# A change to a kernel

A Trainium2 kernel in raw Bass. Each change is traced through the code before it is run; then its result is given, and at the end why.

## The inputs

From the reference program:

~~~python
kernel_name = 'mk_adj_ffn_d2_adj_r2_b71f40'
~~~

The reference program's inputs, by name, type and shape:

~~~text
x: float32 [32, 256, 128]
adj: float32 [32, 256, 256]
L0_gnn_w_se: float32 [3, 128]
L0_gnn_b_se: float32 [3]
L0_gnn_conv1_w: float32 [128, 128, 1]
L0_gnn_bn1_g: float32 [128]
L0_gnn_bn1_b: float32 [128]
L0_gnn_bn1_m: float32 [128]
L0_gnn_bn1_v: float32 [128]
L0_gnn_conv2_w: float32 [128, 128, 17]
L0_gnn_bn2_g: float32 [128]
L0_gnn_bn2_b: float32 [128]
L0_gnn_bn2_m: float32 [128]
L0_gnn_bn2_v: float32 [128]
L0_gnn_w_msg: float32 [128, 128]
L0_gnn_b_msg: float32 [128]
L0_gnn_w_ih: float32 [384, 256]
L0_gnn_b_ih: float32 [384]
L0_gnn_w_hh: float32 [384, 128]
L0_gnn_b_hh: float32 [384]
L0_ffn_W_in: float32 [128, 644]
L0_ffn_conv_w: float32 [384, 4]
L0_ffn_conv_b: float32 [384]
L0_ffn_dt_bias: float32 [4]
L0_ffn_A_log: float32 [4]
L0_ffn_D: float32 [4]
L0_ffn_norm_w: float32 [256]
L0_ffn_W_out: float32 [256, 128]
L0_ffn_W_lin: float32 [128, 128]
L0_ffn_b_lin: float32 [128]
L1_gnn_weight: float32 [128, 128]
L1_gnn_bias: float32 [128]
L1_ffn_router_w: float32 [8, 128]
L1_ffn_w1: float32 [8, 341, 128]
L1_ffn_w2: float32 [8, 128, 341]
L1_ffn_w3: float32 [8, 341, 128]
~~~

## The kernel

This version passes the check below. Parts that the changes do not touch are left out, as marked.

~~~python
from contextlib import ExitStack
import concourse.bass as bass
from concourse import mybir
F32 = mybir.dt.float32
F32R = mybir.dt.float32r
ACT = mybir.ActivationFunctionType
ALU = mybir.AluOpType
AX = mybir.AxisListType
P = 128
BS = 32
N = 256
T = 4
G = 2
S = T * P
STEPS = BS * N // S
NT = STEPS * T
EPS = 1e-5
# ... lines 18 to 20 left out
    def back(self, lag):
        q = self.p - lag
        return Step(self.u + q // self.mod, q % self.mod, self.steps, self.mod)
    def live(self):
        return not isinstance(self.t, int) or 0 <= self.t < self.steps
def run_steps(eng, body, lags, steps=STEPS, mod=2):
    head = lags // mod + 1
    for t in range(mod * head):
        body(Step(t // mod, t % mod, steps, mod))
    with eng.Fori(head, steps // mod) as u:
        for p in range(mod):
            body(Step(u, p, steps, mod))
    for t in range(steps, steps + lags):
        body(Step(t // mod, t % mod, steps, mod))
def need(eng, sem, count):
    if isinstance(count, int) and count <= 0:
        return
    eng.wait_ge(sem, count)
def hold(eng, sem, count):
    need(eng, sem, count)
    if not isinstance(count, int):
        eng.nop(nofuse=True)
class Pair:
    def __init__(self, hi, lo):
        self.hi, self.lo = hi, lo
# ... lines 46 to 48 left out
    pe.matmul(out, lhsT.hi, rhs.hi, start=start, stop=False)
    pe.matmul(out, lhsT.hi, rhs.lo, start=False, stop=False)
    return pe.matmul(out, lhsT.lo, rhs.hi, start=False, stop=stop)
class Phase:
# ... lines 53 to 58 left out
    def sb(self, name, shape, dt=F32):
        return self.ctx.enter_context(self.nc.sbuf_tensor(self.name + name, shape, dt))
    def pair(self, name, shape):
        return Pair(self.sb(name + "_hi", shape, F32R), self.sb(name + "_lo", shape, F32R))
    def psum(self, name, shape):
        return self.ctx.enter_context(self.nc.psum_tensor(self.name + name, shape, F32))
    def sem(self, name):
        self.sems.append(self.nc.alloc_semaphore(name=self.name + name))
        return self.sems[-1]
def column(v):
    return v.rearrange("(p a) -> p a", a=1)
def spread(v, parts=P):
    return bass.AP(v.tensor, v.offset, [[0, parts]] + list(v.ap))
# ... lines 72 to 87 left out
def gnn_phase(nc, x_dram, adjT_dram, adj_dram, w, X, deg, eye):
    TAPS = 17
# ... lines 90 to 92 left out
    MS = M + EVEN - 1
# ... lines 94 to 97 left out
    with ExitStack() as ctx:
        ph = Phase(nc, ctx, "g_")
        sb, pair, sem = ph.sb, ph.pair, ph.sem
# ... lines 101 to 110 left out
        vecs = sb("vecs", [P, 14])
# ... lines 112 to 115 left out
        minus_half = sb("minus_half", [P, 4])
# ... lines 117 to 125 left out
        xs = pair("xs", [P, 2, S])
# ... lines 127 to 129 left out
        hs = pair("hs", [P, G, MS])
# ... lines 131 to 167 left out
        p_z = ph.psum("p_z", [P, S])
# ... lines 169 to 171 left out
        consts = sem("consts")
# ... lines 173 to 189 left out
        ghn_done, gh_ready, r_done, z_done, n_done = (sem(s) for s in ("ghn_done", "gh_ready", "r_done", "z_done", "n_done"))
        tr_ready, tz_ready, rg_ready, u_ready, tn_ready, d_ready, g_ready, hT_ready = (
            sem(s) for s in ("tr_ready", "tz_ready", "rg_ready", "u_ready", "tn_ready", "d_ready", "g_ready", "hT_ready"))
        back_done, x_updated = sem("back_done"), sem("x_updated")
        weights = [(w_lr, w["w_lr"]), (conv1, w["conv1T"]), (w_msg, w["w_msgT"]), (conv2, w["conv2T"]), (w_hh, w["w_hhT"]), (w_ih, w["w_ihT"])]
        FIRST, CONV2 = 3, 3
        stages = [sb(f"stage{k}", [P, dst.hi.shape[1]]) for k, (dst, _) in enumerate(weights)]
        w_in = [sem(f"w_in{k}") for k in range(len(weights))]
# ... lines 198 to 202 left out
            def body(s):
                if s.live():
                    hold(sp, mv_done, T * (s.t - 1))
                    sp.dma_start(X[:, bass.ts(s.t, T), :], x_dram[bass.ts(s.t, T)].rearrange("t p d -> p t d")).then_inc(x_in[s.p], 16)
                    hold(sp, masked, s.t - 1)
                    sp.dma_start(adjT[:, s.p], adjT_dram[bass.ts(s.t, G)].rearrange("g (a m) n -> m g a n", m=P)).then_inc(adj_in[s.p], 16)
                    hold(sp, deg_done, T * (s.t - 1))
                    sp.dma_start(adj[:, s.p], adj_dram[bass.ts(s.t, G)].rearrange("g (a n) m -> n (g a) m", n=P)).then_inc(rows_in[s.p], 16)
                if isinstance(s.t, int) and s.t == 0:
                    sp.dma_start(b_msg[:], spread(w["b_msg"])).then_inc(loaded, 16)
# ... lines 213 to 243 left out
            def body(s):
                a, b = s.back(1), s.back(2)
                if s.live():
                    layer_norm_rstd(pool, s, mv, veps, minus_half, rstd, mv_done, veps_done, rstd_done, xn_ready)
                if a.live():
                    need(pool, t1_ready, a.t + 1)
                    hold(pool, left_ready, a.t)
                    pool.tensor_scalar(t2[:], t1[:], lr_cols[:, 1:2], lr_cols[:, 2:3], ALU.mult, ALU.add).then_inc(t2_ready, 1)
                    pool.wait_ge(t2_ready, a.t + 1)
                    pool.tensor_tensor(q[:], t1[:], t2[:], ALU.mult).then_inc(q_ready, 1)
                    pool.wait_ge(h1_hi_f, 2 * (a.t + 1))
                    pool.tensor_tensor(hsf[:], h1f[:, 1, :, 0:MS], h1f[:, 0, :, 1:1 + MS], ALU.add).then_inc(hs_ready, 1)
                    pool.wait_ge(hs_hi, a.t + 1)
                    need(pool, conv2_done, 2 * a.t)
                    pool.tensor_tensor(hs.lo[:], hsf[:], hs.hi[:].bitcast(F32), ALU.subtract).then_inc(hs_split, 1)
                if b.live():
                    pool.wait_ge(tn_ready, b.t + 1)
                    need(pool, g_ready, b.t)
                    pool.tensor_tensor(xd[:], xf[:, b.p], tn[:], ALU.subtract).then_inc(d_ready, 1)
# ... lines 263 to 430 left out
        def _(pe):
            pe.wait_ge(w_split_first, FIRST)
            pe.wait_ge(bn_ready, 11)
            def body(s):
# ... lines 435 to 506 left out
            run_steps(pe, body, 2)
HEADS = 4
HD = 64
DI = HEADS * HD
# ... lines 511 to 524 stand in the diff
def dt_phase(nc, w, X, XT, table, deg, dinv, next_weights, cum_dram, eye):
    PAIR = 2 * T
    PAIRS = NT // PAIR
    COLS = NT * HEADS
    with ExitStack() as ctx:
        ph = Phase(nc, ctx, "t_")
        sb, sem = ph.sb, ph.sem
        w_dt = sb("w_dt", [P, HEADS])
        b_lin = sb("b_lin", [P, P])
        dt_bias, A_log, A_neg = (sb(s, [P, HEADS]) for s in ("dt_bias", "A_log", "A_neg"))
        upper, ones = sb("upper", [P, P]), sb("ones", [P, P])
        minus_half = sb("minus_half", [P, PAIR])
        eps = sb("eps", [P, 1])
# ... lines 538 to 542 left out
        cum, total = sb("cum", flat), sb("total", flat)
# ... lines 544 to 547 left out
        p_cum, p_total = ph.psum("p_cum", flat), ph.psum("p_total", flat)
# ... lines 549 to 553 left out
        def live(k):
            return 0 <= k < PAIRS
        @block.sync
        def _(sp):
# ... lines 558 to 564 left out
            rows = cum_dram.rearrange("h (c t p) -> c t h p", c=2, p=P)
# ... lines 566 to 571 left out
        def _(pool):
# ... lines 573 to 577 left out
            for k in range(PAIRS + 1):
# ... lines 579 to 585 left out
                if live(b):
# ... lines 587 to 589 left out
                    xt = X[:, b * PAIR:(b + 1) * PAIR, :]
                    pool.tensor_tensor(xt, xt, bb, ALU.add).then_inc(q["biased"], 1)
        @block.scalar
        def _(act):
            act.preload_act_table_set("natural_log_exp_and_others")
            act.wait_ge(q["consts"], 3)
            act.activation(logs[:], deg[:], ACT.Ln, bias=eps[:, 0:1]).then_inc(q["logs_done"], 1)
            act.wait_ge(q["logs_done"], 1)
            act.activation(rough[:], logs[:], ACT.Exp, scale=-0.5).then_inc(q["rough_done"], 1)
            act.wait_ge(q["loaded"], 16 * 5)
            act.activation(A_neg[:], A_log[:], ACT.Exp).then_inc(q["A_ready"], 1)
            for k in range(PAIRS):
                for h in range(2):
                    act.wait_ge(q["xT_done"], 2 * k + h + 1)
                    act.activation(XT[:, (2 * k + h) * S:(2 * k + h + 1) * S], p_xT[k % 2][:, h], ACT.Copy).then_inc(q["XT_ready"], 1)
            act.wait_ge(q["u_ready"], 1)
            act.activation(absu[:], u[:], ACT.Abs).then_inc(q["e_ready"], 1)
            act.wait_ge(q["e_ready"], 1)
            act.activation(e[:], absu[:], ACT.Exp, scale=-1.0).then_inc(q["e_ready"], 1)
# ... lines 609 to 615 stand in the diff
            act.activation(turned[:], p_turned[:], ACT.Copy).then_inc(q["turned_ready"], 1)
        @block.vector
        def _(dve):
            for k in range(PAIRS + 1):
                a = k - 1
                if live(k):
                    need(dve, q["rstd_done"], k - 1)
                    for j in range(PAIR):
                        dve.bn_stats(stats[:, k % 2, j, :], X[:, k * PAIR + j, :]).then_inc(q["stats_done"], 1)
# ... lines 625 to 627 left out
                if live(a):
                    need(dve, q["xT_done"], 2 * (a - 1))
                    dve.wait_ge(q["rstd_done"], a + 1)
                    for j in range(PAIR):
                        dve.tensor_scalar(xn[:, a % 2, j, :], X[:, a * PAIR + j, :], mv[:, a % 2, j, 0:1], rstd[:, a % 2, j:j + 1],
                                          ALU.subtract, ALU.mult).then_inc(q["xn_ready"], 1)
                if k == 2:
                    dve.wait_ge(q["rough_done"], 1)
                    dve.wait_ge(q["consts"], 3)
                    dve.scalar_tensor_tensor(out=vr[:], in0=deg[:], scalar=EPS, in1=rough[:], op0=ALU.add, op1=ALU.mult).then_inc(q["chain"], 1)
# ... lines 638 to 646 left out
            dve.tensor_tensor(u[:], p_dt[:], per_head(dt_bias[:]), ALU.add).then_inc(q["u_ready"], 1)
            dve.wait_ge(q["e_ready"], 3)
            dve.wait_ge(q["u_ready"], 1)
            dve.scalar_tensor_tensor(out=dt[:], in0=u[:], scalar=0.0, in1=l[:], op0=ALU.max, op1=ALU.add).then_inc(q["dt_ready"], 1)
            dve.wait_ge(q["dt_ready"], 1)
# ... lines 652 to 662 stand in the diff
                b = s - 1
                if s < STEPS:
                    k, h = divmod(s, 2)
                    pe.wait_ge(q["xn_ready"], T * (s + 1))
# ... lines 667 to 670 left out
                if b >= 0:
                    if b == 0:
                        pe.wait_ge(q["loaded"], 16 * 5)
                        pe.wait_ge(q["consts"], 3)
                    pe.wait_ge(q["XT_ready"], b + 1)
                    for j in range(T):
                        t = b * T + j
                        last = pe.matmul(p_dt[:, t], XT[:, t * P:(t + 1) * P], w_dt[:], start=True, stop=True)
                    last.then_inc(q["dt_done"], 1)
# ... lines 680 to 974 stand in the diff
TOPK = 2
H = 341
HP = H + 1
CH = [(0, P), (P, P), (2 * P, H - 2 * P)]
PASS = NT + EX
SLOTS = TOPK * PASS
REGION = PASS * P
# ... lines 982 to 985 left out
RES, XN, ROW = 0, P + 4, 2 * P + 4
# ... lines 987 to 989 left out
        return Pair(*(ctx.enter_context(nc.sbuf_tensor(f"{name}_{part}", shape, F32R)) for part in ("hi", "lo")))
    w2 = ctx.enter_context(nc.sbuf_tensor("w2", [P, len(CH), EX, P], F32))
    return pair("w1", [P, EX, HP]), pair("w3", [P, EX, HP]), w2
def dispatch_phase(nc, w, X, dinv, rows, source, words, pad_at, nothing, experts, adjT_dram, sorted_dram, eye):
    ADJ = 5
    XS, AGG, OUT = 1, 2, 3
# ... lines 996 to 999 left out
    PICK, DEST = TAKE, TAKE + 1
    SETS = STEPS + OUT
    KE = TOPK * EX
    END = STEPS + DEST + 1
    w1, w3, w2 = experts
    with ExitStack() as ctx:
        ph = Phase(nc, ctx, "c_")
        sb, sem = ph.sb, ph.sem
        weight, bias = sb("weight", [P, P]), sb("bias", [P, P])
        router, rev = sb("router", [P, EX]), sb("rev", [P, EX])
        before, ones = sb("before", [P, P]), sb("ones", [P, P])
# ... lines 1011 to 1020 left out
        scale, shift = sb("scale", [P, 2, 2, T]), sb("shift", [P, 2, 2, T])
        eps = sb("eps", [P, 1])
        xs = sb("xs", [P, 2, T, P])
# ... lines 1024 to 1050 left out
        weights = [(w["w1T"], w1), (w["w3T"], w3)]
        raw = [wk.lo[:, :, 0:H].bitcast(F32) for _, wk in weights]
        W_STEP = (4, 6)
        def live(s):
            return 0 <= s < STEPS
# ... lines 1056 to 1343 left out
        ph = Phase(nc, ctx, "e_")
        sb, pair, sem = ph.sb, ph.pair, ph.sem
        w1, w3, w2 = experts
        xg = sb("xg", [P, XG, ROW])
        xT = pair("xT", [P, D3, P])
# ... lines 1349 to 1358 left out
        def live(t):
            return 0 <= t < TICKS and t % (PASS + DRAIN) < PASS
# ... lines 1361 to 1475 left out
def build(nc, ins, out_dram, scratch):
    with ExitStack() as ctx:
        X = ctx.enter_context(nc.sbuf_tensor("x_tokens", [P, NT, P], F32))
        eye = ctx.enter_context(nc.sbuf_tensor("eye", [P, P], F32))
        deg, dinv = (ctx.enter_context(nc.sbuf_tensor(name, [P, NT], F32)) for name in ("deg", "dinv"))
        eye_in = ctx.enter_context(nc.semaphore("eye_in"))
        x_dram = ins["x"].rearrange("b (t p) d -> (b t) p d", p=P)
        with nc.Block() as block:
            @block.sync
            def _(sp):
                sp.dma_start(eye[:], ins["eye"]).then_inc(eye_in, 16)
                sp.wait_ge(eye_in, 16)
# ... lines 1488 to 1494 stand in the diff
        pad_at = ctx.enter_context(nc.sbuf_tensor("pad_at", [P, TOPK * EX], I32))
        nothing = ctx.enter_context(nc.sbuf_tensor("nothing", [P, ROW], F32))
        source = ctx.enter_context(nc.sbuf_tensor("source", [P, TOPK, PASS], I32))
        words = ctx.enter_context(nc.sbuf_tensor("words", [P, TOPK, PASS // QUAD], I32))
        rows = ctx.enter_context(nc.sbuf_tensor("rows", [P, NT, ROW], F32))
# ... lines 1500 to 1503 left out
def kernel(x, adj, L0_gnn_w_se, L0_gnn_b_se, L0_gnn_conv1_w, L0_gnn_bn1_g, L0_gnn_bn1_b, L0_gnn_bn1_m, L0_gnn_bn1_v,
# ... lines 1505 to 1511 left out
    def lay(a, *order):
        a = np.asarray(a)
        return np.ascontiguousarray(a.transpose(*order) if order else a)
    lr_const, w_lr = np.zeros((64, 4), np.float32), np.zeros((P, 64), np.float32)
    w_seT, b_se = np.asarray(L0_gnn_w_se).T, np.asarray(L0_gnn_b_se)
    for copy, (left_low, right_low) in enumerate(((0.0, 0.0), (0.0, -1.0), (-1.0, 0.0))):
        for base, low, forms in ((0, left_low, (("s", 0.0, 2.0), ("s", -1.0, 0.0), ("one", 0.0, -1.0))),
                                 (32, right_low, (("s", 0.0, 1.0), ("one", 0.0, 1.0), ("s", 1.0, 0.0)))):
            for form, (of, slope, offset) in enumerate(forms):
                rows = slice(base + 9 * copy + 3 * form, base + 9 * copy + 3 * form + 3)
                lr_const[rows] = np.stack([b_se if of == "s" else np.ones(3), *(np.full(3, v) for v in (slope, offset, low))], axis=1)
                w_lr[:, rows] = w_seT if of == "s" else 0.0
    arrays = {
# ... lines 1525 to 1534 left out
        "w1T": lay(L1_ffn_w1, 2, 0, 1).reshape(P, -1), "w3T": lay(L1_ffn_w3, 2, 0, 1).reshape(P, -1),
        "w2T": lay(L1_ffn_w2, 2, 0, 1).reshape(H, -1), "routerT": lay(L1_ffn_router_w, 1, 0),
        "rev8": np.arange(EX, 0, -1, dtype=np.float32), "before": np.triu(np.ones((P, P), np.float32), 1),
        "slot_no": np.arange(PASS, dtype=np.float32),
        "bases": np.tile(np.arange(EX, dtype=np.float32) * REGION, TOPK),
# ... lines 1540 to 1546 stand in the diff
        "mask": np.concatenate([np.triu(np.ones((P, P), np.float32)), np.ones((P, P), np.float32), np.triu(np.ones((P, P), np.float32))], axis=1),
    }
    nc = bacc.Bacc("TRN2", target_bir_lowering=False, num_devices=1)
    ins = {name: nc.dram_tensor(f"in_{name}", a.shape, F32, kind="ExternalInput").ap() for name, a in arrays.items()}
    out = nc.dram_tensor("out", (BS, N, P), F32, kind="ExternalOutput").ap()
    scratch = {"cum": nc.dram_tensor("cum_scratch", (HEADS, BS * N), F32, kind="Internal").ap(),
               "sorted0": nc.dram_tensor("sorted0_scratch", (ROWS, ROW), F32, kind="Internal").ap(),
               "sorted1": nc.dram_tensor("sorted1_scratch", (ROWS, ROW), F32, kind="Internal").ap()}
# ... lines 1555 to 1557 left out
~~~

## The check

Each version is built for the chip and then run in the instruction-level simulator with its race detector on. The run must end, and the outputs must be finite and agree with the reference within bounds. A version can fail by a data race, a semaphore race, a deadlock, NaN or inf, wrong values, a read of memory that it has not written, or a refusal by the build. The simulator fills memory that was never written with NaN and refuses most reads of bytes that still belong to an earlier tile.

## Change 1, to the kernel above

~~~diff
--- before.py
+++ after.py
@@ -511,14 +511,14 @@
 DS = 64
 XBC = DI + 2 * DS
 TAPS = 4
-HALF_DT, CUM, OFF = 0, 1, 2
+DT, NEG_CUM = 0, 1
 def mamba_weights(nc, ctx, w):
     shapes = {
         "w_in": ([P, DI + XBC], w["W_in_zx"]),
         "w_outT": ([P, DI], w["W_outT"]),
         "w_lin": ([P, P], w["W_lin"]),
         "vecs": ([P, 3 * TAPS + 3 + 2], w["mamba_vecs"]),
-        "half_D": ([P, HEADS], spread(w["D"])),
+        "D": ([P, 2], w["D"]),
         "mask": ([P, 3 * P], w["mask"]),
     }
     return {name: (ctx.enter_context(nc.sbuf_tensor("m_" + name, shape, F32)), src) for name, (shape, src) in shapes.items()}
@@ -609,7 +609,7 @@
             act.wait_ge(q["e_ready"], 2)
             act.activation(l[:], e[:], ACT.Ln, bias=1.0).then_inc(q["e_ready"], 1)
             act.wait_ge(q["dt_ready"], 1)
-            act.activation(table[:, :, HALF_DT], dt[:], ACT.Copy, scale=0.5).then_inc(q["table_ready"], 1)
+            act.activation(table[:, :, DT], dt[:], ACT.Copy).then_inc(q["table_ready"], 1)
             act.wait_ge(q["cum_done"], 2)
             act.activation(total[:], p_total[:], ACT.Copy).then_inc(q["total_ready"], 1)
             act.wait_ge(q["turned_done"], 1)
@@ -652,11 +652,11 @@
             dve.wait_ge(q["A_ready"], 2)
             dve.tensor_tensor(dA[:], dt[:], per_head(A_neg[:]), ALU.mult).then_inc(q["dA_ready"], 1)
             dve.wait_ge(q["cum_done"], 1)
-            dve.tensor_copy(cum[:], p_cum[:]).then_inc(q["cum_ready"], 1)
-            dve.tensor_copy(table[:, :, CUM], p_cum[:]).then_inc(q["table_ready"], 1)
+            dve.tensor_copy(cum[:, 0:NT:2], p_cum[:, 0:NT:2]).then_inc(q["cum_ready"], 1)
             dve.wait_ge(q["total_ready"], 1)
-            dve.wait_ge(q["cum_ready"], 1)
-            dve.tensor_tensor(table[:, :, OFF], total[:], cum[:], ALU.subtract).then_inc(q["table_ready"], 1)
+            dve.tensor_tensor(cum[:, 1:NT:2], p_cum[:, 1:NT:2], total[:, 0:NT:2], ALU.add).then_inc(q["cum_ready"], 1)
+            dve.wait_ge(q["cum_ready"], 2)
+            dve.tensor_scalar(table[:, :, NEG_CUM], cum[:], -1.0, None, ALU.mult).then_inc(q["table_ready"], 1)
         @block.tensor
         def _(pe):
             for s in range(STEPS + 1):
@@ -680,295 +680,227 @@
             pe.wait_ge(q["dA_ready"], 1)
             pe.matmul(p_cum[:], upper[:], dA[:], start=True, stop=True).then_inc(q["cum_done"], 1)
             pe.matmul(p_total[:], ones[:], dA[:], start=True, stop=True).then_inc(q["cum_done"], 1)
-            pe.wait_ge(q["cum_ready"], 1)
+            pe.wait_ge(q["cum_ready"], 2)
             for c in range(2):
                 half = cum[:, c * (NT // 2):(c + 1) * (NT // 2)].rearrange("p t h -> p (t h)")
                 last = pe.transpose(p_turned[:, c], half, eye[:])
             last.then_inc(q["turned_done"], 1)
 def mamba_phase(nc, weights, X, XT, table, cum_dram, eye):
-    CHUNKS = (1, 2, 0)
+    SILU, DEC, W_LAG, Y_LAG, GATED, OUT = 1, 1, 2, 2, 3, 4
     NB = 3 * P
     with ExitStack() as ctx:
         ph = Phase(nc, ctx, "m_")
         sb, sem = ph.sb, ph.sem
-        w_in, w_outT, w_lin, vecs, half_D, mask = (weights[name][0] for name in ("w_in", "w_outT", "w_lin", "vecs", "half_D", "mask"))
+        w_in, w_outT, w_lin, vecs, D, mask = (weights[name][0] for name in ("w_in", "w_outT", "w_lin", "vecs", "D", "mask"))
         w_out = sb("w_out", [P, 2, P])
-        minus_half = sb("minus_half", [P, T])
-        xT = sb("xT", [P, 2, S])
+        minus_half, ones, eps = sb("minus_half", [P, T]), sb("ones", [P, 1]), sb("eps", [P, 1])
         cum = sb("cum", [P, 2, HEADS, S])
-        tab = sb("tab", [P, 2, T, 3, HEADS])
-        xp = sb("xp", [P, 3, G, TAPS - 1 + N])
         c_ = sb("c", [P, 2, 3, G, N])
-        xs = sb("xs", [P, 2, S])
-        BC = sb("BC", [P, 2, S])
-        Ct = sb("Ct", [DS, S])
-        xh = sb("xh", [P, T, DI])
+        xs = sb("xs", [P, 3, 2, S])
+        zs = sb("zs", [P, 4, 2, S])
+        Bt, Ct = sb("Bt", [DS, 2, S]), sb("Ct", [DS, 2, S])
         xdt = sb("xdt", [P, 2, T, DI])
-        xD = sb("xD", [P, 2, T, DI])
-        Gm = sb("Gm", [P, G, NB])
+        Gm = sb("Gm", [P, 2, G, NB])
         dec = sb("dec", [P, G, HEADS, NB])
         W = sb("W", [P, 2, G, HEADS, NB])
-        zz = sb("zz", [P, 2, T, DI])
-        y1 = sb("y1", [P, T, DI])
-        y2 = sb("y2", [P, 2, T, DI])
-        sq = sb("sq", [P, DI])
-        ss, ms, rs = sb("ss", [P, T]), sb("ms", [P, T]), sb("rs", [P, T])
-        half_rs = sb("half_rs", [P, 2, T])
-        yT = sb("yT", [P, 2, S])
-        p_x0 = ph.psum("p_x0", [P, S])
-        p_x12 = ph.psum("p_x12", [P, 2, S])
-        p_z = ph.psum("p_z", [P, T, DI])
-        p_xh = ph.psum("p_xh", [P, T, DI])
+        y1 = sb("y1", [P, 2, S])
+        y2 = sb("y2", [P, 2, 2, S])
+        sq = sb("sq", [P, 2, S])
+        ms, rs = sb("ms", [P, 2, T]), sb("rs", [P, 2, T])
+        p_x = ph.psum("p_x", [P, 3, S])
+        p_zY = ph.psum("p_zY", [P, 2, S])
+        p_hG = ph.psum("p_hG", [P, 2, S])
         p_o = ph.psum("p_o", [P, S])
-        p_yT = p_xh[:].rearrange("p t d -> p (t d)").rearrange("p (c n) -> p c n", c=2)
-        p_Y = p_x12[:].rearrange("p a b -> p (a b)").rearrange("p (t d) -> p t d", t=T)
-        p_G = (p_o[:, 0:NB], p_x0[:, 0:NB])
-        p_x = (p_x0[:], p_x12[:, 0, :], p_x12[:, 1, :])
-        names = ("Ct_ready consts w2_done w2_ready tab_ready x_done x_taken taps tanh_ready silu_ready z_done tz_ready "
-                 "zz_ready xh_done xh_ready xdt_ready xD_ready G_done Gm_ready diag_ready off_ready dec_ready W_ready Y_done "
-                 "y1_ready y2_ready ss_ready ms_ready rs_ready hrs_ready yT_done yT_ready out_done x_updated")
+        p_xh = p_hG[:].rearrange("p a b -> p (a b)").rearrange("p (t d) -> p t d", t=T)
+        p_ss = p_zY[:, 0, 0:T]
+        names = ("consts w2_done w2_ready x_done first_tap taps z_done zs_ready xs_ready B_ready C_ready xh_done xdt_ready G_done Gm_ready "
+                 "clamped dec_ready W_ready Y_done y1_ready y2_ready sq_ready ss_done ms_ready rs_ready out_done x_updated")
         q = {s: sem(s) for s in names.split()}
-        xT_in, cum_in = ([sem(f"{name}_in{p}") for p in range(2)] for name in ("xT", "cum"))
+        cum_in = [sem(f"cum_in{p}") for p in range(2)]
         block = ctx.enter_context(nc.Block())
+        END = STEPS + OUT
+        def live(s):
+            return 0 <= s < STEPS
         @block.sync
         def _(sp):
-            def body(s):
-                if s.live():
-                    hold(sp, q["z_done"], s.t - 1)
-                    hold(sp, q["diag_ready"], 16 * (s.t - 1))
-                    hold(sp, q["off_ready"], 8 * (s.t - 1))
-                    sp.dma_start(xT[:, s.p], XT[:, bass.ts(s.t, S)]).then_inc(xT_in[s.p], 16)
-                    src = cum_dram[:, bass.ts(s.t, S)]
-                    sp.dma_start(cum[:, s.p], src.partition_broadcast(P)).then_inc(cum_in[s.p], 16)
-            run_steps(sp, body, 1)
+            for s in range(STEPS):
+                need(sp, q["dec_ready"], 16 * (s - 1))
+                sp.dma_start(cum[:, s % 2], cum_dram[:, s * S:(s + 1) * S].partition_broadcast(P)).then_inc(cum_in[s % 2], 16)
         @block.gpsimd
         def _(pool):
             pool.memset(minus_half[:], -0.5).then_inc(q["consts"], 1)
-            pool.memset(xp[:], 0.0).then_inc(q["consts"], 1)
-            pool.tensor_scalar(half_D[:], half_D[:], 0.5, None, ALU.mult).then_inc(q["consts"], 1)
+            pool.memset(ones[:], 1.0).then_inc(q["consts"], 1)
+            pool.memset(eps[:], EPS).then_inc(q["consts"], 1)
             pool.wait_ge(q["consts"], 3)
-            def body(s):
-                m, y = s.back(1), s.back(3)
-                if s.live():
-                    hold(pool, q["dec_ready"], s.t - 1)
-                    hold(pool, q["xdt_ready"], s.t - 1)
-                    pool.tensor_copy(tab[:, s.p], table[:, bass.ts(s.t, T)]).then_inc(q["tab_ready"], 1)
-                if y.live():
-                    need(pool, q["zz_ready"], y.t + 1)
-                    need(pool, q["yT_done"], y.t - 1)
-                    need(pool, q["y1_ready"], y.t + 1)
-                    pool.tensor_tensor(y2[:, y.p], y1[:], zz[:, y.p], ALU.mult).then_inc(q["y2_ready"], 1)
-                if m.live():
-                    need(pool, q["Y_done"], m.t - 1)
-                    need(pool, q["tab_ready"], m.t + 1)
-                    need(pool, q["xh_ready"], m.t + 1)
-                    xh4 = xh[:].rearrange("p t (h d) -> p t h d", h=HEADS)
-                    half_dt = tab[:, m.p, :, HALF_DT, :].rearrange("p t (h a) -> p t h a", a=1).broadcast_to([P, T, HEADS, HD])
-                    pool.tensor_tensor(xdt[:, m.p].rearrange("p t (h d) -> p t h d", h=HEADS), xh4, half_dt, ALU.mult).then_inc(q["xdt_ready"], 1)
-                    need(pool, q["y1_ready"], m.t - 1)
-                    for j in range(T):
-                        hD = half_D[:].rearrange("p (h a) -> p h a", a=1).broadcast_to([P, HEADS, HD])
-                        pool.tensor_tensor(xD[:, m.p, j].rearrange("p (h d) -> p h d", h=HEADS), xh4[:, j], hD, ALU.mult).then_inc(q["xD_ready"], 1)
-                    need(pool, q["dec_ready"], m.t + 1)
-                    need(pool, q["Gm_ready"], 2 * (m.t + 1))
-                    g1 = Gm[:, 1].rearrange("p (a n) -> p a n", a=1).broadcast_to([P, HEADS, NB])
-                    pool.tensor_tensor(W[:, m.p, 1], dec[:, 1], g1, ALU.mult).then_inc(q["W_ready"], 1)
-                if y.live():
-                    need(pool, q["rs_ready"], y.t)
-                    hold(pool, q["ss_ready"], T * (y.t + 1))
-                    pool.tensor_scalar(ms[:], ss[:], 1.0 / (4 * DI), EPS, ALU.mult, ALU.add).then_inc(q["ms_ready"], 1)
-                    need(pool, q["hrs_ready"], y.t)
-                    need(pool, q["ms_ready"], y.t + 1)
-                    pool.tensor_tensor(rs[:], ms[:], minus_half[:], ALU.pow).then_inc(q["rs_ready"], 1)
-                    need(pool, q["x_updated"], T * (y.t - 1))
-                    hold(pool, q["rs_ready"], y.t + 1)
-                    pool.tensor_scalar(half_rs[:, y.p], rs[:], 0.5, None, ALU.mult).then_inc(q["hrs_ready"], 1)
-            run_steps(pool, body, 3)
+            for s in range(STEPS):
+                need(pool, q["x_updated"], T * (s - 1))
+                pool.wait_ge(q["ms_ready"], s + 1)
+                pool.tensor_tensor(rs[:, s % 2], ms[:, s % 2], minus_half[:], ALU.pow).then_inc(q["rs_ready"], 1)
         @block.scalar
         def _(act):
-            act.preload_act_table(ACT.Exp)
+            act.preload_act_table(ACT.Silu)
             act.wait_ge(q["consts"], 3)
             act.wait_ge(q["w2_done"], 1)
             for k in range(2):
-                act.activation(w_out[:, k, :], p_z[:, k, 0:P], ACT.Copy, scale=vecs[:, 15 + k:16 + k]).then_inc(q["w2_ready"], 1)
-            def body(s):
-                m, y, o = s.back(1), s.back(3), s.back(4)
-                if o.live():
-                    need(act, q["out_done"], o.t)
-                    need(act, q["yT_done"], o.t + 1)
-                    act.activation(yT[:], p_yT, ACT.Copy).then_inc(q["yT_ready"], 1)
-                if m.live():
-                    need(act, q["G_done"], m.t)
-                    need(act, q["silu_ready"], 2 * m.t + 1)
-                    act.activation(Ct[:], BC[DS:P, m.p, :], ACT.Copy).then_inc(q["Ct_ready"], 1)
-                if s.live():
-                    need(act, q["silu_ready"], 2 * (s.t - 1))
-                    need(act, q["taps"], 9 * s.t)
-                    for i, k in enumerate(CHUNKS):
-                        act.wait_ge(q["x_done"], 3 * s.t + i + 1)
-                        px = p_x[k].rearrange("p (g n) -> p g n", g=G)
-                        act.activation(xp[:, k, :, TAPS - 1:], px, ACT.Copy).then_inc(q["x_taken"], 1)
+                act.activation(w_out[:, k, :], p_zY[:, k, 0:P], ACT.Copy, scale=vecs[:, 15 + k:16 + k]).then_inc(q["w2_ready"], 1)
+            for i in range(END):
+                s, d, y, o = i, i - DEC, i - GATED, i - OUT
+                if live(d):
+                    cc = c_[:, d % 2].rearrange("p k g n -> p k (g n)")
+                    act.wait_ge(q["taps"], 9 * (d + 1))
+                    need(act, q["y1_ready"], 2 * (d - 2))
+                    need(act, q["xh_done"], d - 2)
+                    act.activation(xs[:, d % 3], cc[:, 0:2], ACT.Silu).then_inc(q["xs_ready"], 1)
+                    need(act, q["G_done"], d - 1)
+                    act.activation(Bt[:, d % 2], cc[0:DS, 2], ACT.Silu).then_inc(q["B_ready"], 1)
+                    act.activation(Ct[:, d % 2], cc[DS:P, 2], ACT.Silu).then_inc(q["C_ready"], 1)
+                if live(s):
+                    need(act, q["C_ready"], s - 1)
+                    for k in range(3):
+                        act.wait_ge(q["x_done"], 3 * s + k + 1)
                         last_tap = k * TAPS + TAPS - 1
-                        act.activation(c_[:, s.p, k], px, ACT.Identity, scale=vecs[:, last_tap:last_tap + 1],
-                                       bias=vecs[:, 3 * TAPS + k:3 * TAPS + k + 1]).then_inc(q["x_taken"], 1)
-                if m.live():
-                    act.wait_ge(cum_in[m.p], 16 * (m.u + 1))
-                    need(act, q["W_ready"], 2 * m.t)
-                    act.wait_ge(q["tab_ready"], m.t + 1)
+                        act.activation(c_[:, s % 2, k], p_x[:, k].rearrange("p (g n) -> p g n", g=G), ACT.Identity, scale=vecs[:, last_tap:last_tap + 1],
+                                       bias=vecs[:, 3 * TAPS + k:3 * TAPS + k + 1]).then_inc(q["first_tap"], 1)
+                    act.wait_ge(q["z_done"], s + 1)
+                    need(act, q["y2_ready"], s - 3)
+                    act.activation(zs[:, s % 4], p_zY[:], ACT.Silu).then_inc(q["zs_ready"], 1)
+                if live(o):
+                    act.wait_ge(q["ss_done"], o + 1)
+                    need(act, q["rs_ready"], o - 1)
+                    act.activation(ms[:, o % 2], p_ss, ACT.Identity, scale=1.0 / DI, bias=eps[:, 0:1]).then_inc(q["ms_ready"], 1)
+                if live(d):
+                    act.wait_ge(q["clamped"], d + 1)
+                    need(act, q["W_ready"], 2 * d)
                     for g in range(G):
                         for h in range(HEADS):
-                            act.activation(dec[:, g, h, P:2 * P], cum[:, m.p, h, g * N + P:(g + 1) * N], ACT.Exp,
-                                           bias=tab[:, m.p, 2 * g, OFF, h:h + 1]).then_inc(q["off_ready"], 1)
-                    act.wait_ge(q["diag_ready"], 16 * (m.t + 1))
-                    diag = dec[:].rearrange("p g h (b n) -> p (g h) b n", b=3)[:, :, 0:3:2, :]
-                    act.activation(diag, diag, ACT.Exp).then_inc(q["dec_ready"], 1)
-                    need(act, q["z_done"], m.t + 1)
-                    need(act, q["y2_ready"], m.t - 1)
-                    act.activation(zz[:, m.p], p_z[:], ACT.Tanh, scale=0.5).then_inc(q["tz_ready"], 1)
-                    need(act, q["xdt_ready"], m.t)
-                    need(act, q["xD_ready"], T * m.t)
-                    need(act, q["xh_done"], m.t + 1)
-                    act.activation(xh[:], p_xh[:], ACT.Copy).then_inc(q["xh_ready"], 1)
-                if y.live():
-                    need(act, q["ms_ready"], y.t)
-                    need(act, q["y2_ready"], y.t + 1)
-                    for j in range(T):
-                        need(act, q["ss_ready"], T * y.t + j)
-                        act.activation(sq[:], y2[:, y.p, j], ACT.Square, accum_out=ss[:, j:j + 1]).then_inc(q["ss_ready"], 1)
-                if s.live():
-                    need(act, q["xh_done"], s.t)
-                    need(act, q["G_done"], s.t - 1)
-                    act.wait_ge(q["taps"], 9 * (s.t + 1))
-                    cc = c_[:, s.p].rearrange("p k g n -> p k (g n)")
-                    act.activation(BC[:, s.p], cc[:, 2], ACT.Tanh, scale=0.5).then_inc(q["tanh_ready"], 1)
-                    act.activation(xs[:], cc[:, 0:2], ACT.Tanh, scale=0.5).then_inc(q["tanh_ready"], 1)
-            run_steps(act, body, 4)
+                            for lo, hi, b in ((0, N, 0), (N, NB, 1)):
+                                l0 = g * N + b * P
+                                act.activation(dec[:, g, h, lo:hi], cum[:, d % 2, h, l0:l0 + hi - lo], ACT.Exp,
+                                               bias=table[:, d * T + 2 * g + b, NEG_CUM, h:h + 1]).then_inc(q["dec_ready"], 1)
+                if live(y):
+                    need(act, q["ss_done"], y)
+                    act.wait_ge(q["y2_ready"], y + 1)
+                    act.activation(sq[:], y2[:, y % 2], ACT.Square).then_inc(q["sq_ready"], 1)
         @block.vector
         def _(dve):
-            dve.wait_ge(q["consts"], 3)
-            def body(s):
-                m, v, o = s.back(1), s.back(2), s.back(4)
-                if m.live():
-                    dve.wait_ge(cum_in[m.p], 16 * (m.u + 1))
-                    need(dve, q["W_ready"], 2 * m.t)
-                    dve.wait_ge(q["tab_ready"], m.t + 1)
+            for i in range(END):
+                s, d, v, y, o = i, i - DEC, i - W_LAG, i - GATED, i - OUT
+                if live(y):
+                    dve.wait_ge(q["Y_done"], y + 1)
+                    dve.wait_ge(q["xs_ready"], y + 1)
+                    need(dve, q["y2_ready"], y)
+                    for k in range(2):
+                        dve.scalar_tensor_tensor(out=y1[:, k], in0=xs[:, y % 3, k], scalar=D[:, k:k + 1], in1=p_zY[:, k], op0=ALU.mult, op1=ALU.add).then_inc(q["y1_ready"], 1)
+                if live(v):
+                    dve.wait_ge(q["dec_ready"], 16 * (v + 1))
+                    dve.wait_ge(q["Gm_ready"], 2 * (v + 1))
+                    need(dve, q["Y_done"], v - 1)
                     for g in range(G):
-                        for b in range(2):
-                            for h in range(HEADS):
-                                l0 = g * N + b * P
-                                dve.tensor_scalar(dec[:, g, h, 2 * b * P:(2 * b + 1) * P], cum[:, m.p, h, l0:l0 + P],
-                                                  tab[:, m.p, 2 * g + b, CUM, h:h + 1], 0.0, ALU.subtract, ALU.min).then_inc(q["diag_ready"], 1)
-                if o.live():
-                    need(dve, q["hrs_ready"], o.t + 1)
-                    dve.wait_ge(q["out_done"], o.t + 1)
-                    for j in range(T):
-                        xt = X[:, o.t * T + j, :]
-                        dve.scalar_tensor_tensor(out=xt, in0=p_o[:, j * P:(j + 1) * P], scalar=half_rs[:, o.p, j:j + 1], in1=xt,
+                        gm = Gm[:, v % 2, g].rearrange("p (a n) -> p a n", a=1).broadcast_to([P, HEADS, NB])
+                        dve.tensor_tensor(W[:, v % 2, g], dec[:, g], gm, ALU.mult).then_inc(q["W_ready"], 1)
+                if live(y):
+                    dve.wait_ge(q["y1_ready"], 2 * (y + 1))
+                    dve.wait_ge(q["zs_ready"], y + 1)
+                    need(dve, q["out_done"], y - 1)
+                    need(dve, q["sq_ready"], y - 1)
+                    dve.tensor_tensor(y2[:, y % 2], y1[:], zs[:, y % 4], ALU.mult).then_inc(q["y2_ready"], 1)
+                if live(d):
+                    dve.wait_ge(q["xh_done"], d + 1)
+                    need(dve, q["Y_done"], d - 1)
+                    dt = table[:, d * T:(d + 1) * T, DT].rearrange("p t (h a) -> p t h a", a=1).broadcast_to([P, T, HEADS, HD])
+                    dve.tensor_tensor(xdt[:, d % 2].rearrange("p t (h e) -> p t h e", h=HEADS), p_xh.rearrange("p t (h e) -> p t h e", h=HEADS), dt, ALU.mult).then_inc(q["xdt_ready"], 1)
+                if live(s):
+                    dve.wait_ge(cum_in[s % 2], 16 * (s // 2 + 1))
+                    own = table[:, s * T:(s + 1) * T, NEG_CUM].rearrange("p t (h a) -> p h t a", a=1).broadcast_to([P, HEADS, T, P])
+                    rows = cum[:, s % 2].rearrange("p h (t l) -> p h t l", t=T)
+                    dve.scalar_tensor_tensor(out=rows, in0=own, scalar=-1.0, in1=rows, op0=ALU.mult, op1=ALU.min).then_inc(q["clamped"], 1)
+                    for tap in range(TAPS - 1):
+                        shift = TAPS - 1 - tap
+                        for k in range(3):
+                            if tap == 0:
+                                dve.wait_ge(q["first_tap"], 3 * s + k + 1)
+                            else:
+                                dve.wait_ge(q["taps"], 9 * s + 3 * (tap - 1) + k + 1)
+                            out = c_[:, s % 2, k, :, shift:]
+                            x = p_x[:, k].rearrange("p (g n) -> p g n", g=G)[:, :, 0:N - shift]
+                            dve.scalar_tensor_tensor(out=out, in0=x, scalar=vecs[:, k * TAPS + tap:k * TAPS + tap + 1], in1=out, op0=ALU.mult, op1=ALU.add).then_inc(q["taps"], 1)
+                if live(d):
+                    dve.wait_ge(q["G_done"], d + 1)
+                    need(dve, q["W_ready"], 2 * (d - 1))
+                    for g in range(G):
+                        dve.tensor_tensor(Gm[:, d % 2, g], p_hG[:, g, 0:NB], mask[:], ALU.mult).then_inc(q["Gm_ready"], 1)
+                if live(o):
+                    dve.wait_ge(q["rs_ready"], o + 1)
+                    dve.wait_ge(q["out_done"], o + 1)
+                    for j in range(T):
+                        xt = X[:, o * T + j, :]
+                        dve.scalar_tensor_tensor(out=xt, in0=p_o[:, j * P:(j + 1) * P], scalar=rs[:, o % 2, j:j + 1], in1=xt,
                                                  op0=ALU.mult, op1=ALU.add).then_inc(q["x_updated"], 1)
-                if s.live():
-                    for n, tap in enumerate(range(TAPS - 1)):
-                        for i, k in enumerate(CHUNKS):
-                            if n == 0:
-                                dve.wait_ge(q["x_taken"], 6 * s.t + 2 * (i + 1))
-                            else:
-                                dve.wait_ge(q["taps"], 9 * s.t + 3 * (n - 1) + i + 1)
-                            dve.scalar_tensor_tensor(out=c_[:, s.p, k], in0=xp[:, k, :, tap:tap + N], scalar=vecs[:, k * TAPS + tap:k * TAPS + tap + 1],
-                                                     in1=c_[:, s.p, k], op0=ALU.mult, op1=ALU.add).then_inc(q["taps"], 1)
-                if m.live():
-                    dve.wait_ge(q["tz_ready"], m.t + 1)
-                    dve.scalar_tensor_tensor(out=zz[:, m.p].rearrange("p t d -> p (t d)"), in0=zz[:, m.p].rearrange("p t d -> p (t d)"), scalar=1.0,
-                                             in1=p_z[:].rearrange("p t d -> p (t d)"), op0=ALU.add, op1=ALU.mult).then_inc(q["zz_ready"], 1)
-                    need(dve, q["W_ready"], 2 * m.t)
-                    dve.wait_ge(q["G_done"], m.t + 1)
-                    for g in range(G):
-                        dve.scalar_tensor_tensor(out=Gm[:, g], in0=p_G[g], scalar=0.25, in1=mask[:], op0=ALU.mult, op1=ALU.mult).then_inc(q["Gm_ready"], 1)
-                    dve.wait_ge(q["dec_ready"], m.t + 1)
-                    need(dve, q["Y_done"], m.t - 1)
-                    dve.wait_ge(q["Gm_ready"], 2 * m.t + 1)
-                    g0 = Gm[:, 0].rearrange("p (a n) -> p a n", a=1).broadcast_to([P, HEADS, NB])
-                    dve.tensor_tensor(W[:, m.p, 0], dec[:, 0], g0, ALU.mult).then_inc(q["W_ready"], 1)
-                if v.live():
-                    need(dve, q["xD_ready"], T * (v.t + 1))
-                    need(dve, q["y2_ready"], v.t)
-                    need(dve, q["Y_done"], v.t + 1)
-                    dve.tensor_tensor(y1[:], p_Y, xD[:, v.p], ALU.add).then_inc(q["y1_ready"], 1)
-                if s.live():
-                    cc = c_[:, s.p].rearrange("p k g n -> p k (g n)")
-                    for k, (v_, c) in enumerate(((BC[:, s.p], cc[:, 2]), (xs[:], cc[:, 0:2]))):
-                        dve.wait_ge(q["tanh_ready"], 2 * s.t + k + 1)
-                        dve.scalar_tensor_tensor(out=v_, in0=v_, scalar=1.0, in1=c, op0=ALU.add, op1=ALU.mult).then_inc(q["silu_ready"], 1)
-            run_steps(dve, body, 4)
         @block.tensor
         def _(pe):
             for k in range(2):
-                last = pe.matmul(p_z[:, k, 0:P], w_outT[:, k * P:(k + 1) * P], w_lin[:], start=True, stop=True)
+                last = pe.matmul(p_zY[:, k, 0:P], w_outT[:, k * P:(k + 1) * P], w_lin[:], start=True, stop=True)
             last.then_inc(q["w2_done"], 1)
             pe.wait_ge(q["w2_ready"], 2)
-            def body(s):
-                m, v, o = s.back(1), s.back(2), s.back(4)
-                if o.live():
-                    if v.live():
-                        need(pe, q["xh_ready"], o.t + 3)
-                    need(pe, q["yT_ready"], o.t)
-                    need(pe, q["y2_ready"], o.t + 1)
+            pe.wait_ge(q["consts"], 3)
+            for i in range(END):
+                s, d, v, o = i, i - DEC, i - Y_LAG, i - OUT
+                if live(s):
+                    xT = XT[:, s * S:(s + 1) * S]
+                    need(pe, q["taps"], 9 * s)
+                    need(pe, q["first_tap"], 3 * s)
+                    for k in range(3):
+                        pe.matmul(p_x[:, k], w_in[:, DI + k * P:DI + (k + 1) * P], xT, start=True, stop=True).then_inc(q["x_done"], 1)
+                    need(pe, q["zs_ready"], s)
+                    need(pe, q["y1_ready"], 2 * (s - 2))
                     for k in range(2):
-                        for j in range(T):
-                            last = pe.transpose(p_yT[:, k, j * P:(j + 1) * P], y2[:, o.p, j, k * P:(k + 1) * P], eye[:])
-                    last.then_inc(q["yT_done"], 1)
-                if m.live():
-                    need(pe, q["zz_ready"], m.t)
-                    for j in range(T):
-                        last = pe.matmul(p_z[:, j, :], xT[:, m.p, j * P:(j + 1) * P], w_in[:, 0:DI], start=True, stop=True)
+                        last = pe.matmul(p_zY[:, k], w_in[:, k * P:(k + 1) * P], xT, start=True, stop=True)
                     last.then_inc(q["z_done"], 1)
-                if o.live():
-                    if v.live():
-                        need(pe, q["Gm_ready"], 2 * (o.t + 3))
-                    if not m.live():
-                        need(pe, q["x_updated"], T * o.t)
-                    pe.wait_ge(q["yT_ready"], o.t + 1)
+                if live(d):
+                    need(pe, q["Gm_ready"], 2 * d)
+                    pe.wait_ge(q["xs_ready"], d + 1)
                     for j in range(T):
                         for k in range(2):
-                            last = pe.matmul(p_o[:, j * P:(j + 1) * P], yT[:, k, j * P:(j + 1) * P], w_out[:, k, :], start=k == 0, stop=k == 1)
+                            last = pe.transpose(p_xh[:, j, k * P:(k + 1) * P], xs[:, d % 3, k, j * P:(j + 1) * P], eye[:])
+                    last.then_inc(q["xh_done"], 1)
+                if live(o):
+                    need(pe, q["x_updated"], T * o)
+                    pe.wait_ge(q["y2_ready"], o + 1)
+                    for j in range(T):
+                        for k in range(2):
+                            last = pe.matmul(p_o[:, j * P:(j + 1) * P], y2[:, o % 2, k, j * P:(j + 1) * P], w_out[:, k, :], start=k == 0, stop=k == 1)
                     last.then_inc(q["out_done"], 1)
-                if s.live():
-                    need(pe, q["Gm_ready"], 2 * (s.t - 1))
-                    need(pe, q["y1_ready"], s.t - 2)
-                    need(pe, q["x_taken"], 6 * s.t)
-                    pe.wait_ge(xT_in[s.p], 16 * (s.u + 1))
-                    for k in CHUNKS:
-                        pe.matmul(p_x[k], w_in[:, DI + k * P:DI + (k + 1) * P], xT[:, s.p], start=True, stop=True).then_inc(q["x_done"], 1)
-                if m.live():
-                    need(pe, q["yT_ready"], m.t - 2)
-                    pe.wait_ge(q["silu_ready"], 2 * (m.t + 1))
+                    pe.wait_ge(q["zs_ready"], min(s + 1, STEPS))
+                    need(pe, q["y1_ready"], 2 * min(s - 2, STEPS))
+                    pe.wait_ge(q["sq_ready"], o + 1)
                     for j in range(T):
                         for k in range(2):
-                            last = pe.transpose(p_xh[:, j, k * P:(k + 1) * P], xs[:, k, j * P:(j + 1) * P], eye[:])
-                    last.then_inc(q["xh_done"], 1)
-                if v.live():
-                    if s.live():
-                        pe.wait_ge(q["x_taken"], 6 * s.t + 4)
-                    need(pe, q["y1_ready"], v.t)
-                    pe.wait_ge(q["W_ready"], 2 * (v.t + 1))
-                    pe.wait_ge(q["xdt_ready"], v.t + 1)
+                            last = pe.matmul(p_ss[:, j:j + 1], sq[:, k, j * P:(j + 1) * P], ones[:], start=k == 0, stop=k == 1)
+                    last.then_inc(q["ss_done"], 1)
+                if live(d):
+                    pe.wait_ge(q["xdt_ready"], d + 1)
+                    pe.wait_ge(q["B_ready"], d + 1)
+                    pe.wait_ge(q["C_ready"], d + 1)
+                    for g in range(G):
+                        l0 = g * N
+                        pe.matmul(p_hG[:, g, 0:N], Bt[:, d % 2, l0:l0 + P], Ct[:, d % 2, l0:l0 + N], start=True, stop=True)
+                        last = pe.matmul(p_hG[:, g, N:NB], Bt[:, d % 2, l0 + P:l0 + N], Ct[:, d % 2, l0 + P:l0 + N], start=True, stop=True)
+                    last.then_inc(q["G_done"], 1)
+                if live(v):
+                    pe.wait_ge(q["zs_ready"], min(s + 1, STEPS))
+                    need(pe, q["y1_ready"], 2 * (v - 0))
+                    if live(o):
+                        pe.wait_ge(q["ms_ready"], o + 1)
+                    pe.wait_ge(q["W_ready"], 2 * (v + 1))
+                    pe.wait_ge(q["xdt_ready"], v + 1)
                     for g in range(G):
                         for h in range(HEADS):
+                            k, p0 = h // 2, h % 2 * HD
                             hs = slice(h * HD, (h + 1) * HD)
-                            Wh = W[:, v.p, g, h]
-                            pe.matmul(p_Y[:, 2 * g, hs], Wh[:, 0:P], xdt[:, v.p, 2 * g, hs], start=True, stop=True)
-                            pe.matmul(p_Y[:, 2 * g + 1, hs], Wh[:, P:2 * P], xdt[:, v.p, 2 * g, hs], start=True, stop=False)
-                            last = pe.matmul(p_Y[:, 2 * g + 1, hs], Wh[:, 2 * P:NB], xdt[:, v.p, 2 * g + 1, hs], start=False, stop=True)
+                            l0 = g * N
+                            pe.matmul(p_zY[p0:p0 + HD, k, l0:l0 + N], xdt[:, v % 2, 2 * g, hs], W[:, v % 2, g, h, 0:N], start=True, stop=False)
+                            last = pe.matmul(p_zY[p0:p0 + HD, k, l0 + P:l0 + N], xdt[:, v % 2, 2 * g + 1, hs], W[:, v % 2, g, h, N:NB], start=False, stop=True)
                     last.then_inc(q["Y_done"], 1)
-                if m.live():
-                    need(pe, q["x_updated"], T * (m.t - 2))
-                    need(pe, q["Ct_ready"], m.t + 1)
-                    if s.live():
-                        pe.wait_ge(q["x_taken"], 6 * (s.t + 1))
-                    for g in range(G):
-                        l0 = g * N
-                        pe.matmul(p_G[g][:, 0:N], BC[0:DS, m.p, l0:l0 + P], Ct[:, l0:l0 + N], start=True, stop=True)
-                        last = pe.matmul(p_G[g][:, N:NB], BC[0:DS, m.p, l0 + P:l0 + N], Ct[:, l0 + P:l0 + N], start=True, stop=True)
-                    last.then_inc(q["G_done"], 1)
-            run_steps(pe, body, 4)
 BF16 = mybir.dt.bfloat16
 I32 = mybir.dt.int32
 EX = 8
@@ -1488,7 +1420,7 @@
         gnn_phase(nc, x_dram, ins["adjT"], ins["adj"], ins, X, deg, eye)
         with ExitStack() as table_ctx:
             XT = table_ctx.enter_context(nc.sbuf_tensor("xT_all", [P, NT * P], F32))
-            table = table_ctx.enter_context(nc.sbuf_tensor("table", [P, NT, 3, HEADS], F32))
+            table = table_ctx.enter_context(nc.sbuf_tensor("table", [P, NT, 2, HEADS], F32))
             weights = mamba_weights(nc, table_ctx, ins)
             dt_phase(nc, ins, X, XT, table, deg, dinv, weights, scratch["cum"], eye)
             mamba_phase(nc, weights, X, XT, table, scratch["cum"], eye)
@@ -1540,7 +1472,7 @@
         "restart": np.tile(np.array([0.0] + [1.0] * 8, np.float32), TOPK * EX),
         "gcn_w": lay(L1_gnn_weight), "gcn_b": lay(L1_gnn_bias),
         "W_in_zx": lay(np.asarray(L0_ffn_W_in)[:, :DI + XBC]), "W_dt": lay(np.asarray(L0_ffn_W_in)[:, DI + XBC:]),
-        "dt_bias": lay(L0_ffn_dt_bias), "A_log": lay(L0_ffn_A_log), "D": lay(L0_ffn_D), "b_lin": lay(L0_ffn_b_lin),
+        "dt_bias": lay(L0_ffn_dt_bias), "A_log": lay(L0_ffn_A_log), "D": lay(np.repeat(np.asarray(L0_ffn_D), HD).reshape(2, P), 1, 0), "b_lin": lay(L0_ffn_b_lin),
         "W_outT": lay(L0_ffn_W_out, 1, 0), "W_lin": lay(L0_ffn_W_lin),
         "mamba_vecs": np.concatenate([np.asarray(L0_ffn_conv_w).reshape(3, P, TAPS).transpose(1, 0, 2).reshape(P, -1),
                                       np.asarray(L0_ffn_conv_b).reshape(3, P).T, np.asarray(L0_ffn_norm_w).reshape(2, P).T], axis=1),
~~~

### Trace

1. The diff, in order.
- Constants and weights: `table` slots become `DT, NEG_CUM`, and `half_D` becomes `D` [P,2].
- `dt_phase`: ACT writes `DT` unscaled. DVE makes `cum` continuous over two tiles and writes `NEG_CUM`. PE waits `cum_ready` 2.
- `mamba_phase`: rewritten as a static loop, END = 20. Channels lie on partitions and PSUM is `p_x` 3, `p_zY` 2, `p_hG` 2, `p_o` 1 banks. The semaphores are new.
- `table` shape is [P,64,2,4], and the `D` array is repeated and transposed.

2. Space. Per partition, the printed mamba tensors are, in floats: w_out 256, small ones 6, cum 4096, c_ 3072, xs 3072, zs 4096, Bt and Ct 2048, xdt 2048, Gm 1536, dec 3072, W 6144, y1 1024, y2 2048, sq 1024, ms and rs 16. That is 33558 floats, or 134232 bytes. X and XT add 65536, table 2048, eye/deg/dinv 1024, and the weights 2560+1024+512+68+8+1536 = 5708. The total is 208548, against about 208 KiB usable by the Trainium skill's SBUF page. It fits, and the old phase's roughly 34200 floats were more. PSUM is exactly 8 banks.

3. `D`: four values repeated 64 times, reshaped (2,128) and transposed to [128,2], give channel k*128+p the value of head (k*128+p)//64. The weight list still has six entries, so load counts keep their size. The source is contiguous and the name matches.

4. `dt_phase`. Even tiles of `cum` come from `p_cum`, and odd tiles are `p_cum` odd plus `total` even, after `total_ready` 1. `NEG_CUM` waits `cum_ready` 2, and so does the PE transpose. Both writes to `cum` are covered. `p_cum` is one PSUM input beside an SBUF one, which is legal. So for an odd tile `cum` runs on from the even one.

5. Could `p_zY` collide, since z, Y and the sum of squares share it? In trip i=5, z(5) waits `zs_ready` 5 and `y1_ready` 6 (steps 0..2). Y(2) was made in trip 4 and y1(2) is DVE's first work in trip 5. Then ss(1) waits `zs_ready` 6, so z(5) is read. Y(3) waits `ms_ready` 2, so `p_ss` is read. At the tail, i=18: ss(14) waits y1 32, all of them. At i=19, ss(15) follows `x_updated` 60, which implies ms(14) was read. Ordered throughout.

6. The other banks. `p_x` is rewritten after `taps` 9s and `first_tap` 3s. DVE reads bank k only after ACT's own read of k. `p_hG`: xh(d) waits Gm 2d, and G(d) waits `xdt_ready` d+1. `p_o` waits `x_updated` 4o. No two engines meet in a bank.

7. Accumulation bits. In `p_zY[p0:p0+HD, k]` each head starts with a 256-column `start=True` and then adds on columns 128..255 at once. Heads 0 and 1 sit in different quadrants; the g=1 start clears bits only after g=0 has finished. By the Trainium skill's PSUM page the clear drops bits, not data. The `p_ss` columns finish one by one too. The sums hold.

8. SBUF reuse. xs[d%3] waits y1 2(d-2) and xh d-2, both readers of d-3. zs[s%4] waits y2 s-3. y2[y%2] waits out and sq at y-1. W[v%2] waits Y v-1. Gm[d%2] waits W 2(d-1). Bt/Ct wait G d-1. dec waits W 2d. ms and rs wait rs o-1 and x_updated T(s-1). c_ waits C_ready s-1, the last ACT read of s-2. cum waits dec 16(s-1), and the parity semaphores read 16(s//2+1). Every slot has its reader behind a wait.

9. A cycle? Trip i=5: DVE y1(2) needs Y from trip 4, and W(3) needs dec(3) from ACT trip 4. PE z(5) needs y1(2). ACT silu(4) needs taps of DVE trip 4. PE xh(4) needs xs(4). DVE xdt(4) needs xh(4), and its taps need ACT identities, which need `p_x`. PE ss(1) needs sq(1) of ACT trip 4. ACT dec(4) needs W(3), which DVE issued before xdt. No edge goes backwards. First trips have dead stages with `need` counts at or below zero; trip 19 keeps only o=15, whose sq was made in trip 18.

10. Convolution. `shift = 3 - tap` adds x[n-shift] times the tap within each graph, and zero padding is implied by the narrowed output. The identity with the last tap and bias fills all columns first. Equal to the old form.

11. Decay. The old diagonal was min(cum_l - cum_m, 0), so cum decreases. The old off block was exp(cum_l + total - cum_m), with no clamp. The new code clamps in place: `own` is `NEG_CUM` of tile t on partition p, `rows` is tile t, and the result is min(cum[t,p], cum[t,l]), for all four tiles. Does the off block still read unclamped rows?

12. For g=0 the entry `(0, N, 0)` reads `cum[..., 0:256]` with bias `-cum[tile 0, p]`. Columns 128..255 belong to tile 1 and were clamped by tile 1's own token p. The exponent is therefore min(cum[1,p], cum[1,l]) - cum[0,p]. Take source p=127 and target l=0 of tile 1: the needed exponent is cum[1,0] - cum[0,127], one token of decay. The code gives cum[1,127] - cum[0,127], 128 tokens of decay. The mask for this block is ones, so nothing removes the entry. Nothing reloads `cum` between `clamped` and `dec`.

13. The diagonal blocks are right: entries with l<p become exp(0) and are masked, the others are untouched. In the off block nearly half the entries (l<p) come out too small. The strongest of them, late source to early target, nearly vanish when dt*A is sizeable. The values stay finite because the exponent is never positive. They enter Y, the gated norm, X and then the top-2 routing.

14. Remaining formulae: the ss scale 1/DI with eps matches the old 1/(4 DI) on doubled values; dt is unhalved with true silu; G lost its 0.25 for the same reason. `Ct` moves partitions 64..127 to 0..63 on ACT, as before.

15. Weighing. No ordering or space fault was found. The wrong off-diagonal decay happens on every schedule, in every graph and head. The remaining doubt is its size against the bounds: the state term may be small beside the `D` term. Wrong values are the forecast.

Verdict before the run: it gives wrong values (chance of passing: 24 in 100).

### Result

The version was refused by the build.

~~~text
AssertionError: scalar_tensor_tensor: in0 lowers to [[512, 128], [1, 4], [8, 4], [0, 128]], which has 3 free dimensions of more than one element; the compiler back end takes at most two besides the partition dimension (contiguous dimensions merge: slice or rearrange the operand so that they do, or issue one scalar_tensor_tensor per outer index) (the compiler back end: "ScalarTensorTensor instruction requires 2D or 3D inputs")
  line 1487, in kernel: build(nc, ins, out, scratch)
  line 1426, in build: mamba_phase(nc, weights, X, XT, table, scratch["cum"], eye)
  line 784, in mamba_phase: @block.vector
  line 816, in _: dve.scalar_tensor_tensor(out=rows, in0=own, scalar=-1.0, in1=rows, op0=ALU.mult, op1=ALU.min).then_inc(q["clamped"], 1)
~~~

## Trying a fix

The build refuses the one-instruction clamp. Its `in0`, `own`, lowers to `[[512, 128], [1, 4], [8, 4], [0, 128]]`: 128 partitions, then heads, tiles and a broadcast. Steps 1, 8 and 0 do not merge, so three free dimensions remain where two are allowed. The change set this off with `own` and `rows` over all four tiles. A repair can issue the clamp per tile, over heads and tokens. Splitting alone leaves the fault of steps 11 to 13, because the `(0, N, 0)` exponential also reads the odd tile. So even tiles are clamped in `cum`, while odd diagonals go to `dec[..., N:NB]` and leave `cum` raw. That write must follow the previous `W` reads, hence its place among the `d` work. The other printed `scalar_tensor_tensor` calls have at most two free dimensions.

~~~diff
--- before.py
+++ after.py
@@ -770,5 +770,5 @@
                     act.activation(ms[:, o % 2], p_ss, ACT.Identity, scale=1.0 / DI, bias=eps[:, 0:1]).then_inc(q["ms_ready"], 1)
                 if live(d):
-                    act.wait_ge(q["clamped"], d + 1)
+                    act.wait_ge(q["clamped"], T * (d + 1))
                     need(act, q["W_ready"], 2 * d)
                     for g in range(G):
@@ -776,5 +776,6 @@
                             for lo, hi, b in ((0, N, 0), (N, NB, 1)):
                                 l0 = g * N + b * P
-                                act.activation(dec[:, g, h, lo:hi], cum[:, d % 2, h, l0:l0 + hi - lo], ACT.Exp,
+                                src = dec[:, g, h, lo:hi] if b else cum[:, d % 2, h, l0:l0 + hi - lo]
+                                act.activation(dec[:, g, h, lo:hi], src, ACT.Exp,
                                                bias=table[:, d * T + 2 * g + b, NEG_CUM, h:h + 1]).then_inc(q["dec_ready"], 1)
                 if live(y):
@@ -806,4 +807,11 @@
                     dve.tensor_tensor(y2[:, y % 2], y1[:], zs[:, y % 4], ALU.mult).then_inc(q["y2_ready"], 1)
                 if live(d):
+                    dve.wait_ge(cum_in[d % 2], 16 * (d // 2 + 1))
+                    need(dve, q["W_ready"], 2 * d)
+                    for j in range(T):
+                        own = table[:, d * T + j, NEG_CUM].rearrange("p (h a) -> p h a", a=1).broadcast_to([P, HEADS, P])
+                        rows = cum[:, d % 2, :, j * P:(j + 1) * P]
+                        clamp = dec[:, j // 2, :, N:NB] if j % 2 else rows
+                        dve.scalar_tensor_tensor(out=clamp, in0=own, scalar=-1.0, in1=rows, op0=ALU.mult, op1=ALU.min).then_inc(q["clamped"], 1)
                     dve.wait_ge(q["xh_done"], d + 1)
                     need(dve, q["Y_done"], d - 1)
@@ -811,8 +819,4 @@
                     dve.tensor_tensor(xdt[:, d % 2].rearrange("p t (h e) -> p t h e", h=HEADS), p_xh.rearrange("p t (h e) -> p t h e", h=HEADS), dt, ALU.mult).then_inc(q["xdt_ready"], 1)
                 if live(s):
-                    dve.wait_ge(cum_in[s % 2], 16 * (s // 2 + 1))
-                    own = table[:, s * T:(s + 1) * T, NEG_CUM].rearrange("p t (h a) -> p h t a", a=1).broadcast_to([P, HEADS, T, P])
-                    rows = cum[:, s % 2].rearrange("p h (t l) -> p h t l", t=T)
-                    dve.scalar_tensor_tensor(out=rows, in0=own, scalar=-1.0, in1=rows, op0=ALU.mult, op1=ALU.min).then_inc(q["clamped"], 1)
                     for tap in range(TAPS - 1):
                         shift = TAPS - 1 - tap
~~~

Each clamp now has two free dimensions, and the off block reads raw `cum`. ACT waits for four increments per step, `dec_ready` stays at 16, and no memory is added. DVE clamps step d after W(d-1), which needs only ACT's previous trip, so no cycle appears; the reload of `cum` follows `dec_ready` and hence the clamps. The remaining risk is a fault elsewhere in the rewritten phase that the build refusal hid, such as the partial-column accumulation or Silu numerics. Chance of passing: 77 in 100.

The patched version passed the check.

The run confirms that the version builds and passes in the simulator; it was not run on a chip. The patch cures the refusal for the check. No run tested the raw off-block rows apart from the split. "which needs only ACT's previous trip" is too narrow: `W(v)` also waits `Gm_ready` 2(v+1) and `Y_done` v-1, both from earlier trips. The patch gives up clamping one trip early, and clamping in one instruction.

## Why change 1 failed

The limit comes from the message: the compiler back end takes a `scalar_tensor_tensor` operand with at most two free dimensions that do not merge. The removed code kept clear of it with one `tensor_scalar` per `g`, `b` and `h`, whose rows had a single free dimension.

A second rule holds by the code, though no run showed its breach alone: a clamp in place is right only if each later reader wants the clamped rows. The removed code wrote its clamped differences into `dec` and left `cum` as loaded.

On a chip. The build refuses this version, so no program exists and nothing reaches a chip.

The trace in hindsight. Step 11 quoted the content of `own` and `rows` and judged only the arithmetic; no step wrote out the operand as steps and counts. The printed `table` shape and `.broadcast_to([P, HEADS, T, P])` were enough to do so. The numeric limit is printed only in the message, but the form was visible as the highest-rank new operand of that instruction. The taps beside it use two free dimensions, and the one other new view with three, the broadcast `dt` that scales `xdt`, goes to a `tensor_tensor`.

Step 12's finding stands by the code: the off block would read clamped rows, and the patched version removes that by sending the odd tile's clamped rows to `dec`. The refusal came first, so the wrong values forecast in step 15 were never reached. The pass of the patched version does not show whether they would have exceeded the bounds.

To carry over. When a change gives a `scalar_tensor_tensor` rearranged or broadcast views, as when it folds several per-block calls into one, write each operand as step and count pairs, merge what is contiguous, and count the free dimensions left against the limit of two that the build enforces.
